# A change to a kernel

A Trainium2 kernel in raw Bass. Each change is traced through the code before it is run; then its result is given, and at the end why.

## The inputs

From the reference program:

~~~python
kernel_name = 'mk_conv_preact_d2_conv_nchw384_r2_e15f68'
~~~

The reference program's inputs, by name, type and shape:

~~~text
x: float32 [16, 192, 32, 32]
L0_conv_in_proj_w: float32 [844, 192]
L0_conv_conv_w: float32 [448, 1, 3, 3]
L0_conv_conv_b: float32 [448]
L0_conv_dt_bias: float32 [12]
L0_conv_A_log: float32 [12]
L0_conv_D: float32 [12]
L0_conv_norm_w: float32 [384]
L0_conv_norm_b: float32 [384]
L0_conv_out_proj_w: float32 [192, 384]
L1_conv_W_proj: float32 [416, 192]
L1_conv_b_proj: float32 [416]
L1_conv_A_log: float32 [192, 16]
L1_conv_D: float32 [192]
L1_conv_dt_bias: float32 [192]
L1_conv_W_out: float32 [192, 192]
L1_conv_b_out: float32 [192]
~~~

## The kernel

This version passes the check below. Parts that the changes do not touch are left out, as marked.

~~~python
from contextlib import ExitStack
import concourse.bass as bass
from concourse import mybir
ALU = mybir.AluOpType
ACT = mybir.ActivationFunctionType
F32 = mybir.dt.float32
BF16 = mybir.dt.bfloat16
AX_X = mybir.AxisListType.X
P = 128
B, C, H, W = 16, 192, 32, 32
L = H * W
Q = 128
NCH = L // Q
CB_ = C - P
GROUP = 6
NG = C // GROUP
GEPS = 1e-5
LEPS = 1e-5
DI = 384
NS = 32
NH = 12
HD = 32
XM = DI // P
CONVD = DI + 2 * NS
PROJ0 = 2 * DI + 2 * NS + NH
ZD = DI + NH
HPB = 4
NRB = NH // HPB
MASKED = -1e30
S1 = 16
PROJ1 = 2 * C + 2 * S1
DG = P // S1
NDG = C // DG
HALF = L // 2
CPH = HALF // Q
UNITS = 2 * NDG
SLOTS = UNITS
# ... lines 38 to 50 stand in the diff
MID = 1
P1_TILES = (("dA", 0), ("xdB", 0), ("xdB", 1), ("xA", 0), ("B", 0), ("C", 0), ("dA", 1), ("xA", 1), ("B", 1), ("C", 1))
EARLY = 6
RING = 4
MID_STORE_AT = 8
YQ = 2
YG = NDG // YQ
class Signal:
    def __init__(self, sem, per_image):
        self.sem, self.per_image = sem, per_image
    def at(self, n, k):
        return n * self.per_image + k
# ... lines 63 to 69 left out
def build(nc, scratch, x_d, inw_d, cw_d, cb_d, dtb_d, alog0_d, d0_d, nw_d, nb_d, outw_d,
          wp_d, bp_d, alog1_d, d1_d, dtb1_d, wo_d, bo_d, out_d):
    with ExitStack() as ctx:
        def sb(name, shape, dt=F32):
            return ctx.enter_context(nc.sbuf_tensor(name, shape, dt))
        def sem(name):
            return ctx.enter_context(nc.semaphore(name))
        def sig(name, per_image):
            return Signal(sem(name), per_image)
# ... lines 79 to 85 stand in the diff
        P1_BANKS = (3, 4, 5, 6, 7, 0, 5, 6, 7, 5)
        ident = sb("ident", [P, P])
        identb = sb("identb", [P, P], BF16)
        upper = sb("upper", [P, P])
        ones = sb("ones", [P, P])
# ... lines 91 to 95 left out
        wt0a = sb("wt0a", [P, PROJ0])
        wt0b = sb("wt0b", [CB_, PROJ0])
        wo0 = sb("wo0", [P, XM, C])
        wt1a = sb("wt1a", [P, WCOLS])
        wt1b = sb("wt1b", [CB_ + 2, WCOLS])
# ... lines 101 to 106 stand in the diff
        aneg0 = sb("aneg0", [P, NH])
        dcol = sb("dcol", [P, XM])
        diagd = sb("diagd", [P, XM, P])
        nwc = sb("nwc", [P, XM])
        nbc = sb("nbc", [P, XM])
        aneg1 = sb("aneg1", [P, NDG])
        d1c = sb("d1c", [P, 2])
        boc = sb("boc", [P, 2])
# ... lines 115 to 126 left out
        cpad = [sb(f"cpad{m}", [P, H + 2, W + 2]) for m in range(XM)]
        bcpad = sb("bcpad", [P, H // 2 + 2, W + 2])
        xs = [sb(f"xs{m}", [P, L]) for m in range(XM)]
        bcacc = sb("bcacc", [P, HALF])
        bs = sb("bs", [NS, L])
        cs_ = sb("cs_", [NS, L])
# ... lines 133 to 143 left out
        xtok = sb("xtok", [P, 2, DI + NS])
        cbt = sb("cbt", [P, 2, Q])
        att = sb("att", [P, 2, NH, Q])
        xw = sb("xw", [P, 2, DI])
        state = sb("state", [NS, DI])
# ... lines 149 to 154 left out
        yzt = sb("yzt", [P, 2, XM, Q])
        x1a = [sb(f"x1a{p}", [P, L]) for p in range(2)]
        x1b = [sb(f"x1b{p}", [CB_, L]) for p in range(2)]
        xcm = [sb(f"xcm{p}", [P, 3, HALF]) for p in range(2)]
        brep = [sb(f"brep{p}", [P, L]) for p in range(2)]
        crep = [sb(f"crep{p}", [P, L]) for p in range(2)]
        delta = sb("delta", [P, 3, HALF])
        u1 = sb("u1", [P, 3, HALF])
        drep = sb("drep", [P, RING, HALF])
        urep = sb("urep", [P, RING, HALF])
        decay = sb("decay", [P, 2, HALF])
        hst = sb("hst", [P, 3, HALF])
# ... lines 167 to 174 stand in the diff
        s_const = sem("constants_made")
        s_pool = sem("pool_constants")
        s_wload = sem("weights_loaded")
        s_wps = sem("weight_transposed")
        s_wev = sem("weight_copied")
        s_prep = sem("weights_prepared")
# ... lines 181 to 189 left out
        fill_copied = sig("fill_copied", FILLS)
        conv_done = sig("conv_done", len(CONV_GROUPS))
        silu_done = sig("silu_done", 2 * XM + 4)
# ... lines 193 to 208 left out
        row_ps = sig("row_ps", NCH * NRB)
        row_exp = sig("row_exp", NCH * NRB)
# ... lines 211 to 228 left out
        p1_copied = sig("p1_copied", 10)
# ... lines 230 to 236 left out
        delta_read = [sig(f"delta_read{k}", 16 * UNITS // RING) for k in range(RING)]
        u_read = [sig(f"u_read{k}", 16 * UNITS // RING) for k in range(RING)]
        w_made = sig("w_made", UNITS)
        decay_ready = sig("decay_ready", UNITS)
        scanned = sig("scanned", UNITS)
        carried = sig("carried", NDG)
        hc_ready = sig("hc_ready", UNITS)
# ... lines 244 to 252 stand in the diff
        dve_mid_steps = sig("dve_mid_steps", DVE_MID_STEPS)
        act_mid_steps = sig("act_mid_steps", ACT_MID_STEPS)
        block = ctx.enter_context(nc.Block())
        def bc(ap, shape):
            return ap.to_broadcast(shape)
        def chunk_at(s, stage):
            c, odd = divmod(s - SSD_AT - stage, 2)
# ... lines 260 to 268 left out
        nat0 = attv[:, 0:7 * C].rearrange("p (r c) -> p r c", c=C)
        nato = attv[:, 7 * C:11 * C].rearrange("p (r c) -> p r c", c=DI)
        natp = attv[:, 11 * C:15 * C].rearrange("p (r c) -> p r c", c=C)
        natw = y0[:, 0, :].rearrange("p (r c) -> p r c", c=C)
        jobs = []
        for r in range(7):
            n = min(P, PROJ0 - r * P)
            parts = [(0, n, r * P if r < 3 else ZD + (r - 3) * P)]
            if r == 6:
                parts = [(0, 2 * NS, ZD + DI), (2 * NS, NH, DI)]
            for c0, kn, dst in ((0, P, wt0a), (P, CB_, wt0b)):
                jobs.append((nat0[0:n, r, c0:c0 + kn], n, kn, [(dst[0:kn, d:d + w], s, w) for s, w, d in parts]))
        for r in range(2):
            n = P if r == 0 else CB_
            for m in range(XM):
                jobs.append((nato[0:n, r, m * P:(m + 1) * P], n, P, [(wo0[:, m, r * P:r * P + n], 0, n)]))
        for r in range(4):
            n = min(P, PROJ1 - r * P)
            for c0, kn, dst in ((0, P, wt1a), (P, CB_, wt1b)):
                outs = [(dst[0:kn, r * P:r * P + n], 0, n)]
                if r == 1:
                    outs = [(dst[0:kn, P:P + CB_], 0, CB_), (dst[0:kn, COL_D:COL_D + CB_], CB_, CB_)]
                if r == 2:
                    outs = [(dst[0:kn, COL_D + CB_:COL_D + P], 0, CB_), (dst[0:kn, COL_DB:COL_DB + CB_], CB_, CB_)]
                if r == 3:
                    outs = [(dst[0:kn, d:d + P].rearrange("p (n d) -> p n d", d=DG), s0, S1) for s0, d in ((0, COL_B), (S1, COL_C))]
# ... lines 295 to 306 left out
        def _(sp):
            n = [0]
            def load(dst, src):
                sp.dma_start(dst, src, allow_slow_non_contiguous=True).then_inc(s_wload, 16)
                n[0] += 1
            def load_x(k):
                sp.dma_start(xa[:, :], x_d[k, 0:P, :]).then_inc(x_loaded.sem, 16)
                sp.dma_start(xb[:, :], x_d[k, P:C, :]).then_inc(x_loaded.sem, 16)
# ... lines 315 to 325 left out
            for h in range(2):
                load(cw[h * 2 * NS:(h + 1) * 2 * NS, XM, :], cw_d[DI:CONVD, :])
                load(cb[h * 2 * NS:(h + 1) * 2 * NS, XM:XM + 1], cb_d[DI:CONVD].rearrange("(p a) -> p a", a=1))
# ... lines 329 to 336 left out
            load(d1c[:, 0:1], d1_d[0:P].rearrange("(p a) -> p a", a=1))
            for h in range(2):
                load(d1c[h * CB_:(h + 1) * CB_, 1:2], d1_d[P:C].rearrange("(p a) -> p a", a=1))
            sp.wait_ge(s_const, 1)
            load(boc[:, 0:1], bo_d[0:P].rearrange("(p a) -> p a", a=1))
            load(boc[0:CB_, 1:2], bo_d[P:C].rearrange("(p a) -> p a", a=1))
            bp = bp_d.rearrange("(a n) -> a n", a=1)
            for d, s0, w in ((0, 0, C), (COL_D, C, P), (COL_DB, C + P, CB_)):
                load(wt1b[CB_:CB_ + 1, d:d + w], bp[:, s0:s0 + w])
            load(bbc[CB_:CB_ + 1, :], bp[:, 2 * C:2 * C + 2 * S1])
# ... lines 347 to 349 left out
            def keep(par, which, src, piece, done):
                if piece == MID:
                    for h in range(2):
                        sp.dma_start(scratch[par, which, P:C, h * HALF:(h + 1) * HALF],
                                     src[h * CB_:(h + 1) * CB_, MID, :]).then_inc(done.sem, 16)
                else:
                    h = piece // 2
                    sp.dma_start(scratch[par, which, 0:P, h * HALF:(h + 1) * HALF], src[:, piece, :]).then_inc(done.sem, 16)
            def read_repeated(b, i, par, prev):
                hf, g = i // NDG, i % NDG
                if i == 0:
                    sp.wait_ge(kept_first.sem, kept_first.at(b, 16 * 6))
                elif i >= RING or prev:
                    sp.wait_ge(scanned.sem, scanned.at(b, i - RING + 1))
                for which, (dst, read) in enumerate(((drep, delta_read), (urep, u_read))):
                    if which == 1 and i == NDG - 1:
                        sp.wait_ge(kept_second.sem, kept_second.at(b, 16 * 2))
                    src = scratch[par, which, g * DG:(g + 1) * DG, hf * HALF:(hf + 1) * HALF]
# ... lines 368 to 375 stand in the diff
                        if s == MID_STORE_AT:
                            sp.wait_ge(delta_ready.sem, delta_ready.at(b, 2))
                            keep(par, 0, delta, 2, kept_second)
                            sp.wait_ge(u1_second.sem, u1_second.at(b, 1))
                            keep(par, 1, u1, 2, kept_second)
                        read_repeated(b, s, par, end)
                    if load_next and s == PRE_AT + RING:
                        sp.wait_ge(x1_ready.sem, x1_ready.at(b + 1, 2 * NCH))
                        load_x(b + 2)
                if first:
                    sp.wait_ge(delta_ready.sem, delta_ready.at(b + 1, 1))
                    for piece in (0, MID):
                        keep(1 - par, 0, delta, piece, kept_first)
                    sp.wait_ge(u1_first.sem, u1_first.at(b + 1, 1))
                    for piece in (0, MID):
# ... lines 391 to 393 left out
            with sp.Fori(0, (B - 4) // 2) as i:
# ... lines 395 to 400 left out
            sp.wait_ge(stored.sem, B * 32)
        @block.gpsimd
        def _(pool):
# ... lines 404 to 409 left out
            nc.gpsimd.memset(boc[:, :], 0.0).then_inc(s_const, 1)
            pool.wait_ge(s_const, 1)
            made_before(nc.gpsimd.memset(xnb[CB_:CB_ + 2, :], 1.0))
            for t in (ident, identb, maskneg):
# ... lines 414 to 436 left out
            pool.wait_ge(s_prep, PREPS)
# ... lines 438 to 440 left out
            def scaled_x(n, c):
# ... lines 442 to 446 left out
                nc.gpsimd.tensor_tensor(xw[:, c % 2, :].rearrange("p (h d) -> p h d", d=HD),
                                        xtok[:, c % 2, 0:DI].rearrange("p (h d) -> p h d", d=HD),
                                        bc(wend[:, c, :].unsqueeze(2), [P, NH, HD]), ALU.mult).then_inc(xw_ready.sem, 1)
            def attention(n, c, h0, h1):
                pool.wait_ge(row_exp.sem, row_exp.at(n, NRB * c + h1 // HPB))
                pool.wait_ge(cbt_copied.sem, cbt_copied.at(n, c + 1))
                a = att[:, c % 2, h0:h1, :]
                nc.gpsimd.tensor_tensor(a, a, bc(cbt[:, c % 2, :].unsqueeze(1), [P, h1 - h0, Q]),
                                        ALU.mult).then_inc(att_ready.sem, 1)
# ... lines 456 to 475 left out
            def second_half(n, s, par):
                if s == 4:
                    pool.wait_ge(delta_ready.sem, delta_ready.at(n, 2))
                    nc.gpsimd.tensor_tensor(u1[:, 2, :], delta[:, 2, :], xcm[par][:, 2, :], ALU.mult).then_inc(u1_second.sem, 1)
            def states_by_c(n, i, par, prev):
                hf = i // NDG
                pool.wait_ge(scanned.sem, scanned.at(n, i + 1))
                if i == 0:
                    pool.wait_ge(p1_copied.sem, p1_copied.at(n, EARLY))
                if i == NDG:
                    pool.wait_ge(p1_copied.sem, p1_copied.at(n, 10))
                if i >= 2 or prev:
                    pool.wait_ge(y_sum_ps.sem, y_sum_ps.at(n, i - 1))
                nc.gpsimd.tensor_tensor(hc[:, i % 2, :], hst[:, i % 3, :], crep[par][:, hf * HALF:(hf + 1) * HALF],
                                        ALU.mult).then_inc(hc_ready.sem, 1)
# ... lines 491 to 503 left out
        def _(act):
            nc.scalar.preload_act_table_set(EXP_LN)
            for j, (_, n, kn, outs) in enumerate(jobs):
                act.wait_ge(s_wps, j + 1)
                for dst, s, w in outs:
# ... lines 509 to 511 left out
                    nc.scalar.copy(dst, src).then_inc(s_wev, 1)
# ... lines 513 to 518 left out
            act.wait_ge(s_prep, PREPS)
            def copy_fill(n, k):
                ps = bank[FILL_BANKS[k % 3]]
                act.wait_ge(fill_ps.sem, fill_ps.at(n, k + 1))
                if k == 6:
                    ins = nc.scalar.copy(dtx[:, :, :].rearrange("p c h -> p (c h)"), ps[:, 0:NCH * NH])
                elif k == 4:
                    ins = nc.scalar.copy(bcpad[:, 1:17, 1:W + 1], ps[:, :].rearrange("p (r w) -> p r w", w=W))
                elif k == 5:
                    nc.scalar.copy(bcpad[0:64, 17, 1:W + 1], ps[0:64, 0:W])
                    ins = nc.scalar.copy(bcpad[64:P, 0, 1:W + 1], ps[64:P, 0:W])
                else:
                    m, h = FILL_TILES[k]
                    ins = nc.scalar.copy(cpad[m][:, 1 + 16 * h:17 + 16 * h, 1:W + 1],
                                         ps[:, :].rearrange("p (r w) -> p r w", w=W))
                ins.then_inc(fill_copied.sem, 1)
            def exp_rows(n, c, r):
                act.wait_ge(row_ps.sem, row_ps.at(n, NRB * c + r + 1))
# ... lines 537 to 540 left out
                for k in range(HPB):
                    h = HPB * r + k
                    ins = nc.scalar.activation(att[:, c % 2, h, :], bank[ROW_BANKS[r]][:, k * Q:(k + 1) * Q], ACT.Exp,
                                               bias=ncs[:, c, h:h + 1])
                ins.then_inc(row_exp.sem, 1)
            def first_block(n, s, step, par, last, again):
                for k, at in enumerate(FILL_AT):
                    if s == at + 1:
                        copy_fill(n, k)
                if s == 10:
# ... lines 551 to 553 left out
                    act.wait_ge(dte_ready.sem, dte_ready.at(n, 1))
                    nc.scalar.activation(dtl[:, :, :], dte[:, :, :], ACT.Ln, bias=1.0).then_inc(dtl_ready.sem, 1)
                if s == 12:
                    act.wait_ge(csum_ready.sem, csum_ready.at(n, 1))
# ... lines 558 to 576 stand in the diff
                    if c >= 2:
                        act.wait_ge(o0_ps.sem, o0_ps.at(n, c - 1))
                    for m in range(XM):
                        ins = nc.scalar.activation(yzt[:, c % 2, m, :], bank[B_CBT][:, (m + 1) * Q:(m + 2) * Q],
                                                   ACT.Identity, bias=nbc[:, m:m + 1], scale=nwc[:, m:m + 1])
# ... lines 582 to 587 left out
                if c >= 0:
# ... lines 589 to 593 left out
                    nc.scalar.copy(xtok[:, c % 2, :], bank[B_XY][:, 0:DI + NS]).then_inc(xt_copied.sem, 1)
                    act.wait_ge(cb_ps.sem, cb_ps.at(n, c + 1))
                    if c >= 2:
                        act.wait_ge(att_ready.sem, att_ready.at(n, 2 * (c - 1)))
                    nc.scalar.copy(cbt[:, c % 2, :], bank[B_CBT][:, 0:Q]).then_inc(cbt_copied.sem, 1)
                for k in range(EARLY):
                    if s == PRE_AT + P1_AT[k] + 1:
# ... lines 601 to 612 stand in the diff
                if what == "xdB":
                    rows_h = slice(h * CB_, (h + 1) * CB_)
                    nc.scalar.copy(xcm[par][rows_h, MID, :], ps[0:CB_, :])
                    nc.scalar.copy(delta[rows_h, MID, :], ps[CB_:P, :]).then_inc(p1_copied.sem, 1)
                else:
                    dst = {"dA": delta[:, PIECE[h], :], "xA": xcm[par][:, PIECE[h], :],
                           "B": brep[par][:, h * HALF:(h + 1) * HALF], "C": crep[par][:, h * HALF:(h + 1) * HALF]}[what]
                    nc.scalar.copy(dst, ps[:, :]).then_inc(p1_copied.sem, 1)
            def softplus_parts(n, h, step):
                cc = slice(0, 2) if h == 0 else slice(2, 3)
                act.wait_ge(p1_copied.sem, p1_copied.at(n, 3 if h == 0 else EARLY + 1))
# ... lines 624 to 627 left out
                nc.scalar.activation(sp_l[:, cc, :], sp_e[:, cc, :], ACT.Ln, bias=1.0).then_inc(spl_ready.sem, 1)
# ... lines 629 to 636 left out
                        copy_projected(n, k, par, False, False)
            def copy_y(n, q, prev):
                hf, k = q // YQ, q % YQ
                act.wait_ge(y_sum_ps.sem, y_sum_ps.at(n, YG * (q + 1)))
                if q == 0 and prev:
# ... lines 642 to 651 stand in the diff
                        first_block(b + 1, s, step, 1 - par, scan, end)
                    if scan:
                        read = delta_read[s % RING]
                        act.wait_ge(read.sem, read.at(b, 16 * (s // RING + 1)))
                        if s >= 2 or end:
                            act.wait_ge(scanned.sem, scanned.at(b, s - 1))
                        g = s % NDG
                        nc.scalar.activation(decay[:, s % 2, :], drep[:, s % RING, :], ACT.Exp,
                                             scale=aneg1[:, g:g + 1]).then_inc(decay_ready.sem, 1)
                        if 2 <= s < NDG + 2:
                            act.wait_ge(scanned.sem, scanned.at(b, s - 1))
                            nc.scalar.copy(carry[:, s - 2:s - 1], hst[:, (s - 2) % 3, HALF - 1:HALF]).then_inc(carried.sem, 1)
                        for q in range(2 * YQ - 1):
                            if s == YG * (q + 1) + 2:
                                copy_y(b, q, end)
# ... lines 667 to 672 stand in the diff
        def _(dve):
            dve.wait_ge(s_const, 2)
            nc.vector.tensor_reduce(sel[:, :], ident[:, :].rearrange("p (n d) -> p d n", d=DG), AX_X, ALU.add).then_inc(s_prep, 1)
            dve.wait_ge(s_wload, 16 * NLOADS)
# ... lines 677 to 682 stand in the diff
            def channel_stats(t, k, n, h):
                return nc.vector.bn_stats(st[0:n, k, h, :], t[:, h * HALF:(h + 1) * HALF])
            def channel_moments():
                nc.vector.memset(spare[:, :], 0.0)
                nc.vector.bn_aggr(mv[:, 0, :], st[:, 0, :, :].rearrange("p a s -> p (a s)")).then_inc(stats_ready.sem, 1)
                nc.vector.bn_aggr(mv[0:CB_, 1, :], st[0:CB_, 1, :, :].rearrange("p a s -> p (a s)")).then_inc(stats_ready.sem, 1)
            def group_deviation(n, g, step):
                dve.wait_ge(gmean_ps.sem, gmean_ps.at(n, g + 1))
                step(nc.vector.tensor_scalar(gm[:, :], bank[3][:, 0:2], 1.0 / GROUP, None, ALU.mult))
                step(nc.vector.tensor_tensor(gd[:, :], mv[:, :, 0], gm[:, :], ALU.subtract))
                step(nc.vector.tensor_tensor(gd[:, :], gd[:, :], gd[:, :], ALU.mult))
                nc.vector.tensor_tensor(gq[:, :], gd[:, :], mv[:, :, 1], ALU.add).then_inc(gdev_ready.sem, 1)
            def group_variance(n, g):
                dve.wait_ge(gvar_ps.sem, gvar_ps.at(n, g + 1))
                nc.vector.tensor_scalar(gv[:, :], bank[4][:, 0:2], 1.0 / GROUP, GEPS, ALU.mult, ALU.add).then_inc(gve_ready.sem, 1)
            def normalise_groups(n, g, ta, tb):
                dve.wait_ge(grstd_ready.sem, grstd_ready.at(n, g + 1))
                nc.vector.tensor_scalar(xna[:, :], ta, gm[:, 0:1], gr[:, 0:1], ALU.subtract, ALU.mult).then_inc(xn_ready.sem, 1)
                nc.vector.tensor_scalar(xnb[0:CB_, :], tb, gm[0:CB_, 1:2], gr[0:CB_, 1:2],
                                        ALU.subtract, ALU.mult).then_inc(xn_ready.sem, 1)
# ... lines 703 to 711 stand in the diff
                if t == 0:
                    ins = nc.vector.tensor_scalar(accv, win, cw[:, m, 0:1], None, ALU.mult)
                else:
                    ins = nc.vector.scalar_tensor_tensor(accv, win, cw[:, m, t:t + 1], accv, ALU.mult, ALU.add)
                if t < 8:
                    step(ins)
                else:
                    ins.then_inc(conv_done.sem, 1)
            def softplus(v, e, l, u, out, step):
                step(nc.vector.tensor_scalar(u, e, 1.0, None, ALU.add))
                step(nc.vector.scalar_tensor_tensor(u, u, -1.0, e, ALU.add, ALU.subtract))
                step(nc.vector.tensor_tensor(u, l, u, ALU.subtract))
                return nc.vector.scalar_tensor_tensor(out, v, 0.0, u, ALU.max, ALU.add)
            def carry_state(n, c, step):
                sv = state[:, :].rearrange("p (h d) -> p h d", d=HD)
                dve.wait_ge(state_ps.sem, state_ps.at(n, c + 1))
                if c == 0:
                    nc.vector.tensor_copy(state[:, :], bank[B_STATE][0:NS, 0:DI]).then_inc(state_ready.sem, 1)
                    return
                step(nc.vector.tensor_tensor(sv, sv, bc(cexp[0:NS, 1, c, :].unsqueeze(2), [NS, NH, HD]), ALU.mult))
                nc.vector.tensor_tensor(state[:, :], state[:, :], bank[B_STATE][0:NS, 0:DI], ALU.add).then_inc(state_ready.sem, 1)
            def from_state(n, c):
                dve.wait_ge(inter_ps.sem, inter_ps.at(n, c))
                nc.vector.tensor_tensor(yint[:, c % 2, :].rearrange("p (h d) -> p h d", d=HD),
                                        bank[B_STATE][:, 0:DI].rearrange("p (h d) -> p h d", d=HD),
                                        bc(cexp[:, 0, c, :].unsqueeze(2), [P, NH, HD]), ALU.mult).then_inc(yint_ready.sem, 1)
            def chunk_output(n, c, step):
# ... lines 739 to 743 left out
                else:
                    dve.wait_ge(yint_ready.sem, yint_ready.at(n, c))
                    ins = nc.vector.tensor_tensor(y0[:, c % 2, :], yint[:, c % 2, :], bank[B_XY][:, 0:DI], ALU.add)
# ... lines 747 to 751 left out
                nc.vector.tensor_scalar(lve[:, c % 2:c % 2 + 1], lmv[:, c % 2, 1:2], LEPS, None, ALU.add).then_inc(lve_ready.sem, 1)
            def normalise(n, c):
                dve.wait_ge(lrs_ready.sem, lrs_ready.at(n, c + 1))
                nc.vector.tensor_scalar(y0[:, c % 2, :], y0[:, c % 2, :], lmv[:, c % 2, 0:1], lrs[:, c % 2:c % 2 + 1],
                                        ALU.subtract, ALU.mult).then_inc(ynorm_ready.sem, 1)
            def gate(n, c):
# ... lines 758 to 760 left out
                nc.vector.tensor_tensor(yz, yz, bank[B_GATE][:, 0:DI], ALU.mult).then_inc(gated.sem, 1)
            def residual(n, c, par):
                dve.wait_ge(o0_ps.sem, o0_ps.at(n, c + 1))
                t = slice(c * Q, (c + 1) * Q)
                nc.vector.tensor_tensor(x1a[par][:, t], bank[B_OUT][:, 0:Q], xa[:, t], ALU.add).then_inc(x1_ready.sem, 1)
                nc.vector.tensor_tensor(x1b[par][:, t], bank[B_OUT][0:CB_, Q:2 * Q], xb[:, t], ALU.add).then_inc(x1_ready.sem, 1)
            def first_block_soon(n, s, step, par, last, again):
# ... lines 768 to 775 left out
                if s == 9:
                    dve.wait_ge(fill_copied.sem, fill_copied.at(n, 7))
                    nc.vector.tensor_tensor(dtx[:, :, :], dtx[:, :, :], bc(dtb[:, :].unsqueeze(1), [P, NCH, NH]),
                                            ALU.add).then_inc(dtx_ready.sem, 1)
                if s == 11:
                    dve.wait_ge(dtl_ready.sem, dtl_ready.at(n, 1))
                    step(softplus(dtx[:, :, :], dte[:, :, :], dtl[:, :, :], dtu[:, :, :], dt0[:, :, :], step))
                    nc.vector.tensor_tensor(da0[:, :, :], dt0[:, :, :], bc(aneg0[:, :].unsqueeze(1), [P, NCH, NH]),
                                            ALU.mult).then_inc(da_ready.sem, 1)
# ... lines 785 to 790 left out
                if s == 13:
# ... lines 792 to 794 left out
                    nc.vector.tensor_tensor(wend[:, :, :], wend[:, :, :], dt0[:, :, :], ALU.mult).then_inc(wend_ready.sem, 1)
# ... lines 796 to 821 left out
            def first_block_later(n, s, step, par, again):
# ... lines 823 to 829 left out
                if 0 <= s - CONV_AT < len(TAPS):
                    for k in range(sum(TAPS[:s - CONV_AT]), sum(TAPS[:s - CONV_AT + 1])):
                        conv_tap(n, k, step)
                c = chunk_at(s, SSD_LAST)
                if c in (CPH - 1, NCH - 1):
                    h = c // CPH
                    dve.wait_ge(x1_ready.sem, x1_ready.at(n, 2 * (c + 1)))
                    channel_stats(x1a[par], 0, P, h)
                    ins = channel_stats(x1b[par], 1, CB_, h)
# ... lines 839 to 843 left out
                if s == PRE_AT + 8:
                    dve.wait_ge(delta_ready.sem, delta_ready.at(n, 1))
                    dve.wait_ge(p1_copied.sem, p1_copied.at(n, 4))
                    nc.vector.tensor_tensor(u1[:, 0:2, :], delta[:, 0:2, :], xcm[par][:, 0:2, :], ALU.mult).then_inc(u1_first.sem, 1)
            def softplus_piece(n, h, step):
                cc = slice(0, 2) if h == 0 else slice(2, 3)
# ... lines 850 to 852 left out
            def inputs(b, i, par):
                hf = i // NDG
                if i == 0:
                    dve.wait_ge(p1_copied.sem, p1_copied.at(b, EARLY))
                if i == NDG:
                    dve.wait_ge(p1_copied.sem, p1_copied.at(b, 10))
                read = u_read[i % RING]
                dve.wait_ge(read.sem, read.at(b, 16 * (i // RING + 1)))
                w = urep[:, i % RING, :]
                nc.vector.tensor_tensor(w, w, brep[par][:, hf * HALF:(hf + 1) * HALF], ALU.mult).then_inc(w_made.sem, 1)
            def scan_unit(n, i, prev):
# ... lines 864 to 867 left out
                    dve.wait_ge(hc_ready.sem, hc_ready.at(n, i - 2))
                    if 3 <= i < NDG + 3:
                        dve.wait_ge(carried.sem, carried.at(n, i - 2))
                if hf:
# ... lines 872 to 899 stand in the diff
                        if end:
                            scan_unit(b - 1, UNITS - 1, False)
                    elif scan:
                        scan_unit(b, s - 1, end)
                    if scan:
# ... lines 905 to 914 stand in the diff
            passes(dve, run)
        @block.tensor
        def _(pe):
            pe.wait_ge(s_const, 2)
            pe.wait_ge(s_wload, 16 * NLOADS)
            for j, (src, n, kn, outs) in enumerate(jobs):
                if j >= 8:
                    pe.wait_ge(s_wev, copies[j - 8])
                nc.tensor.transpose(bank[j % 8][0:kn, 0:n], src, ident[0:n, 0:n]).then_inc(s_wps, 1)
            pe.wait_ge(s_prep, PREPS)
            pe.wait_ge(s_wev, copies[-1] + 2)
            def mm(out, lhsT, rhs, start, stop):
                return nc.tensor.matmul(out, lhsT, rhs, start=start, stop=stop, skip_group_check=True)
            def group_sum(out, stats):
                for m in range(2):
                    mm(out[:, m:m + 1], ga[:, m * P:(m + 1) * P], stats[0], True, False)
                    ins = mm(out[:, m:m + 1], gb[:, m * P:(m + 1) * P], stats[1], False, True)
# ... lines 932 to 938 left out
            def fill(n, k):
# ... lines 940 to 942 left out
                if k >= 3:
                    pe.wait_ge(fill_copied.sem, fill_copied.at(n, k - 2))
                if k == 6:
                    for c in range(NCH):
                        t = slice(c * Q, (c + 1) * Q)
                        o = ps[:, c * NH:(c + 1) * NH]
                        mm(o, xna[:, t], wt0a[:, DI:ZD], True, False)
                        ins = mm(o, xnb[0:CB_, t], wt0b[:, DI:ZD], False, True)
                elif k in (4, 5):
                    w0 = ZD + DI
                    for h, (t0, w) in enumerate(((0, HALF), (HALF, HALF)) if k == 4 else ((HALF, W), (HALF - W, W))):
                        o = ps[64 * h:64 * (h + 1), 0:w]
                        mm(o, wt0a[:, w0:w0 + 2 * NS], xna[:, t0:t0 + w], True, False)
# ... lines 956 to 963 left out
            def rows(n, c, r):
# ... lines 965 to 969 left out
                mm(ps[:, :].rearrange("p (h q) -> p h q", q=Q), identb[:, :],
                   bc(maskneg[:, :].unsqueeze(1), [P, HPB, Q]), False, True).then_inc(row_ps.sem, 1)
            def transposed_x(n, c):
                t = slice(c * Q, (c + 1) * Q)
                if c == CPH:
                    pe.wait_ge(silu_done.sem, silu_done.at(n, 2 * XM + 4))
# ... lines 976 to 979 left out
                nc.tensor.transpose(bank[B_XY][:, DI:DI + NS], bs[:, t], ident[0:NS, 0:NS]).then_inc(xt_ps.sem, 1)
            def b_by_c(n, c):
# ... lines 982 to 986 left out
                mm(bank[B_CBT][:, 0:Q], bs[:, t], cs_[:, t], True, True).then_inc(cb_ps.sem, 1)
            def own_state(n, c):
# ... lines 989 to 991 left out
                mm(bank[B_STATE][0:NS, 0:DI], xtok[:, c % 2, DI:DI + NS], xw[:, c % 2, :], True, True).then_inc(state_ps.sem, 1)
            def from_state(n, c):
                pe.wait_ge(state_ready.sem, state_ready.at(n, c))
                mm(bank[B_STATE][:, 0:DI], cs_[:, c * Q:(c + 1) * Q], state[:, :], True, True).then_inc(inter_ps.sem, 1)
# ... lines 996 to 1036 left out
            def first_block(n, s, again):
                if s == 1:
                    if again is not None:
                        pe.wait_ge(p1_copied.sem, p1_copied.at(n - 1, EARLY))
# ... lines 1041 to 1043 left out
                for k, at in enumerate(FILL_AT):
                    if s == at:
                        if k == 0 and again is not None:
                            pe.wait_ge(p1_copied.sem, p1_copied.at(n - 1, 10))
                        fill(n, k)
                if s == 11:
                    pe.wait_ge(da_ready.sem, da_ready.at(n, 1))
                    pe.wait_ge(fill_copied.sem, fill_copied.at(n, FILLS))
                    w = NCH * NH
                    mm(bank[B_CSUM][:, 0:w], upper[:, :], da0[:, :, :].rearrange("p c h -> p (c h)"), True, True)
                    mm(bank[B_CSUM][:, w:2 * w], ones[:, :], da0[:, :, :].rearrange("p c h -> p (c h)"), True, True).then_inc(cs_ps.sem, 1)
                c = chunk_at(s, 0)
                if c >= 0:
                    if c == 0:
                        pe.wait_ge(silu_done.sem, silu_done.at(n, XM + 4))
                        pe.wait_ge(csum_ready.sem, csum_ready.at(n, 1))
                    b_by_c(n, c)
                    if c >= 1:
                        pe.wait_ge(row_exp.sem, row_exp.at(n, NRB * c - 1))
# ... lines 1063 to 1068 left out
                if c >= 0:
                    if c >= 1:
                        from_state(n, c)
                    pe.wait_ge(row_exp.sem, row_exp.at(n, NRB * c + 1))
# ... lines 1073 to 1076 left out
                if c >= 0:
                    if c >= 1:
                        pe.wait_ge(row_exp.sem, row_exp.at(n, NRB * c))
                    rows(n, c, 2)
                if s == PRE_AT + 1:
                    group_means(n, 1)
                if s == PRE_AT + 2:
                    group_variances(n, 1)
                for k in range(EARLY):
# ... lines 1086 to 1091 stand in the diff
                o = bank[P1_BANKS[k]]
                c0 = {"xA": 0, "xdB": P, "dA": COL_D, "B": COL_B, "C": COL_C}[what]
                t = slice(h * HALF, (h + 1) * HALF)
                mm(o[:, :], wt1a[:, c0:c0 + P], xna[:, t], True, False)
                mm(o[:, :], wt1b[:, c0:c0 + P], xnb[:, t], False, True).then_inc(p1_ps.sem, 1)
            def second_half(n, s):
                if s == 0:
                    pe.wait_ge(p1_copied.sem, p1_copied.at(n, EARLY))
# ... lines 1100 to 1103 left out
                if s == 2:
                    pe.wait_ge(p1_copied.sem, p1_copied.at(n, EARLY + 1))
                    project(n, EARLY + 3)
            def sum_states(n, i, prev):
                g = i % YG
                if g == 0:
                    q = i // YG
                    if q:
                        pe.wait_ge(y1_copied.sem, y1_copied.at(n, q))
                    elif prev:
                        pe.wait_ge(y1_copied.sem, y1_copied.at(n - 1, 2 * YQ))
                pe.wait_ge(hc_ready.sem, hc_ready.at(n, i + 1))
                for c in range(CPH):
# ... lines 1117 to 1164 stand in the diff
        ("L0_conv_D", (NH,)), ("L0_conv_norm_w", (DI,)), ("L0_conv_norm_b", (DI,)),
        ("L0_conv_out_proj_w", (C, DI)), ("L1_conv_W_proj", (PROJ1, C)), ("L1_conv_b_proj", (PROJ1,)),
        ("L1_conv_A_log", (C, S1)), ("L1_conv_D", (C,)), ("L1_conv_dt_bias", (C,)),
        ("L1_conv_W_out", (C, C)), ("L1_conv_b_out", (C,))]
def kernel(**inputs):
# ... lines 1170 to 1179 left out
    args.append(nc.dram_tensor("out_0_dram", (B, C, L), _mybir.dt.float32, kind="ExternalOutput").ap())
    scratch = nc.dram_tensor("scratch", (2, 2, C, L), _mybir.dt.float32, kind="Internal").ap()
    build(nc, scratch, *args)
    r = _run(nc, [arrays], core_ids=[0])
    return r.results[0]["out_0_dram"].reshape(B, C, H, W)
~~~

## The check

Each version is built for the chip and then run in the instruction-level simulator with its race detector on. The run must end, and the outputs must be finite and agree with the reference within bounds. A version can fail by a data race, a semaphore race, a deadlock, NaN or inf, wrong values, a read of memory that it has not written, or a refusal by the build. The simulator fills memory that was never written with NaN and refuses most reads of bytes that still belong to an earlier tile.

## Change 1, to the kernel above

~~~diff
--- before.py
+++ after.py
@@ -38,13 +38,13 @@
 FILLS = 9
 FILL_AT = (4, 4, 5, 5, 6, 6, 7, 9, 9)
 CONV_AT = 6
-TAPS = (5, 5, 5, 5, 5, 5, 5, 3, 6, 3, 3, 3, 3, 3, 3, 1)
+TAPS = (6, 6, 6, 6, 6, 6, 5, 5, 4, 3, 3, 3, 4)
 CONV_GROUPS = ((0, 0), (1, 0), (3, 0), (2, 0), (0, 1), (1, 1), (2, 1))
-SSD_AT = 15
+SSD_AT = 14
 SSD_LAST = 9
 PRE_AT = SSD_AT + 2 * (NCH - 1) + SSD_LAST
 P1_AT = (4, 4, 5, 5, 6, 7)
-TAIL_AT = 6
+END_AT = (31, 4)
 COL_DB, COL_D, COL_B, COL_C = C, 2 * P, 2 * C, 2 * C + P
 WCOLS = 2 * C + 2 * P
 PIECE = (0, 2)
@@ -79,7 +79,7 @@
         bank = [ctx.enter_context(nc.psum_tensor(f"bank{i}", [P, 512], F32)) for i in range(8)]
         B_GATE, B_OUT, B_YSUM = 0, 1, 2
         B_XY, B_CBT, B_STATE = 3, 4, 5
-        B_YT = 0
+        B_YT, B_LAST = 6, 7
         FILL_BANKS = (3, 4, 5)
         B_CSUM = 3
         ROW_BANKS = (6, 6, 7)
@@ -101,6 +101,8 @@
         bbc = sb("bbc", [CB_ + 1, 2 * S1])
         wo1a = sb("wo1a", [P, C])
         wo1b = sb("wo1b", [P, C])
+        wod1a = sb("wod1a", [P, C])
+        wod1b = sb("wod1b", [P, C])
         cw = sb("cw", [P, XM + 1, 9])
         cb = sb("cb", [P, XM + 1])
         dtb = sb("dtb", [P, NH])
@@ -167,8 +169,8 @@
         carry = sb("carry", [P, NDG])
         hc = sb("hc", [P, 2, HALF])
         y1 = sb("y1", [P, NCH, C])
-        y1ta = sb("y1ta", [P, 2, Q])
-        y1tb = sb("y1tb", [P, 2, Q])
+        y1ta = xw[:, 0, 0:2 * Q].rearrange("p (k q) -> p k q", q=Q)
+        y1tb = xw[:, 1, 0:2 * Q].rearrange("p (k q) -> p k q", q=Q)
         attv = att[:, :, :, :].rearrange("p a h q -> p (a h q)")
         sp_e = attv[:, 0:3 * HALF].rearrange("p (c d) -> p c d", d=HALF)
         sp_l = attv[:, 3 * HALF:6 * HALF].rearrange("p (c d) -> p c d", d=HALF)
@@ -244,9 +246,10 @@
         y_sum_ps = sig("y_sum_ps", UNITS)
         y1_copied = sig("y1_copied", 2 * YQ)
         y1t_ps = sig("y1t_ps", NCH)
-        y1t_made = sig("y1t_made", NCH)
+        y1t_copied = sig("y1t_copied", NCH)
+        x1_ps = sig("x1_ps", NCH)
         o1_ps = sig("o1_ps", NCH)
-        out_ready = sig("out_ready", 2 * NCH)
+        out_ready = sig("out_ready", NCH)
         stored = sig("stored", 32)
         dve_steps = sig("dve_steps", DVE_STEPS)
         act_steps = sig("act_steps", ACT_STEPS)
@@ -368,8 +371,8 @@
                     sp.dma_start(dst[:, i % RING, :], bc(src.unsqueeze(0), [S1, DG, HALF])).then_inc(read[i % RING].sem, 16)
             def traffic(b, par, scan, end, first, load_next):
                 for s in range(SLOTS):
-                    if end and s == TAIL_AT + NCH + RING:
-                        sp.wait_ge(out_ready.sem, out_ready.at(b - 1, 2 * NCH))
+                    if end and s == END_AT[1] + CPH + RING + 1:
+                        sp.wait_ge(out_ready.sem, out_ready.at(b - 1, NCH))
                         sp.dma_start(out_d[b - 1, 0:P, :], x1a[1 - par][:, :]).then_inc(stored.sem, 16)
                         sp.dma_start(out_d[b - 1, P:C, :], x1b[1 - par][:, :]).then_inc(stored.sem, 16)
                     if scan:
@@ -558,19 +561,6 @@
                     nc.scalar.activation(lndt[:, :, :], lndt[:, :, :], ACT.Ln).then_inc(lndt_ready.sem, 1)
                     nc.scalar.activation(cexp[:, :, :, :], csum[:, :, :, :], ACT.Exp).then_inc(cexp_ready.sem, 1)
                     nc.scalar.activation(wend[:, :, :], wend[:, :, :], ACT.Exp).then_inc(wexp_ready.sem, 1)
-                if s in SILU_AT:
-                    half = SILU_AT.index(s)
-                    act.wait_ge(conv_done.sem, conv_done.at(n, (4, 7)[half]))
-                    for m in range(XM):
-                        v = xs[m][:, half * HALF:(half + 1) * HALF]
-                        nc.scalar.activation(v, v, ACT.Silu, bias=cb[:, m:m + 1]).then_inc(silu_done.sem, 1)
-                    if half == 0:
-                        for h in range(2):
-                            for k, dst in enumerate((bs, cs_)):
-                                r = 64 * h + NS * k
-                                nc.scalar.activation(dst[:, h * HALF:(h + 1) * HALF], bcacc[r:r + NS, :], ACT.Silu,
-                                                     bias=cb[r:r + NS, XM:XM + 1]).then_inc(silu_done.sem, 1)
-                    nc.scalar.preload_act_table_set(EXP_LN)
                 c = chunk_at(s, 6)
                 if c >= 0:
                     act.wait_ge(yt_ps.sem, yt_ps.at(n, c + 1))
@@ -601,12 +591,26 @@
                         copy_projected(n, k, par, last, again)
                 if s == PRE_AT + 6:
                     softplus_parts(n, 0, step)
+            def silu(n, s):
+                if s in SILU_AT:
+                    half = SILU_AT.index(s)
+                    act.wait_ge(conv_done.sem, conv_done.at(n, (4, 7)[half]))
+                    for m in range(XM):
+                        v = xs[m][:, half * HALF:(half + 1) * HALF]
+                        nc.scalar.activation(v, v, ACT.Silu, bias=cb[:, m:m + 1]).then_inc(silu_done.sem, 1)
+                    if half == 0:
+                        for h in range(2):
+                            for k, dst in enumerate((bs, cs_)):
+                                r = 64 * h + NS * k
+                                nc.scalar.activation(dst[:, h * HALF:(h + 1) * HALF], bcacc[r:r + NS, :], ACT.Silu,
+                                                     bias=cb[r:r + NS, XM:XM + 1]).then_inc(silu_done.sem, 1)
+                    nc.scalar.preload_act_table_set(EXP_LN)
             def copy_projected(n, k, par, last, again):
                 act.wait_ge(p1_ps.sem, p1_ps.at(n, k + 1))
                 if k == 0 and last:
                     act.wait_ge(kept_second.sem, kept_second.at(n - 1, 16 * 2))
                 if k == 0 and again:
-                    act.wait_ge(y1t_made.sem, y1t_made.at(n - 2, NCH))
+                    act.wait_ge(y1t_copied.sem, y1t_copied.at(n - 2, NCH))
                     act.wait_ge(hc_ready.sem, hc_ready.at(n - 2, UNITS))
                 what, h = P1_TILES[k]
                 ps = bank[P1_BANKS[k]]
@@ -642,10 +646,27 @@
                     act.wait_ge(y1t_ps.sem, y1t_ps.at(n - 1, NCH))
                 nc.scalar.copy(y1[:, CPH * hf:CPH * (hf + 1), k * YG * DG:(k + 1) * YG * DG],
                                bank[B_YSUM][:, 0:CPH * YG * DG].rearrange("p (c d) -> p c d", d=YG * DG)).then_inc(y1_copied.sem, 1)
+            def finish(n, s, h, par):
+                j = s - END_AT[h]
+                r = slice(h * CB_, (h + 1) * CB_)
+                if 0 <= j < CPH:
+                    k = CPH * h + j
+                    act.wait_ge(y1t_ps.sem, y1t_ps.at(n, k + 1))
+                    if k >= 2:
+                        act.wait_ge(o1_ps.sem, o1_ps.at(n, k - 1))
+                    nc.scalar.copy(y1ta[:, k % 2, :], bank[B_YT][:, 0:Q])
+                    nc.scalar.copy(y1tb[r, k % 2, :], bank[B_YT][r, Q:2 * Q]).then_inc(y1t_copied.sem, 1)
+                if 1 <= j <= CPH:
+                    k = CPH * h + j - 1
+                    act.wait_ge(o1_ps.sem, o1_ps.at(n, k + 1))
+                    t = slice(k * Q, (k + 1) * Q)
+                    nc.scalar.activation(x1a[par][:, t], bank[B_LAST][:, 0:Q], ACT.Identity, bias=boc[:, 0:1])
+                    nc.scalar.activation(x1b[par][:, t], bank[B_LAST][0:CB_, Q:2 * Q], ACT.Identity,
+                                         bias=boc[0:CB_, 1:2]).then_inc(out_ready.sem, 1)
             def run(b, par, scan, end, first):
                 step = Steps(act, act_steps, b + 1)
                 mid_step = Steps(act, act_mid_steps, b)
-                for s in range(SLOTS if scan or first else TAIL_AT + NCH + 1):
+                for s in range(SLOTS if scan or first else END_AT[1] + CPH + 1):
                     if scan:
                         second_half(b, s, par, mid_step)
                     if first:
@@ -667,6 +688,11 @@
                     if end:
                         if s == 2:
                             copy_y(b - 1, 2 * YQ - 1, False)
+                        finish(b - 1, s, 1, 1 - par)
+                    if scan:
+                        finish(b, s, 0, par)
+                    if first:
+                        silu(b + 1, s)
                 assert not first or step.done == ACT_STEPS, step.done
             passes(act, run)
         @block.vector
@@ -677,6 +703,8 @@
             for m in range(XM):
                 nc.vector.tensor_scalar(diagd[:, m, :], ident[:, :], dcol[:, m:m + 1], None, ALU.mult).then_inc(s_prep, 1)
             dve.wait_ge(s_wev, copies[-1] + 4)
+            nc.vector.tensor_scalar(wod1a[:, :], wo1a[:, :], d1c[:, 0:1], None, ALU.mult).then_inc(s_prep, 1)
+            nc.vector.tensor_scalar(wod1b[:, :], wo1b[:, :], d1c[:, 1:2], None, ALU.mult).then_inc(s_prep, 1)
             nc.vector.tensor_scalar(aneg0[:, :], aneg0[:, :], -1.0, None, ALU.mult).then_inc(s_prep, 1)
             nc.vector.tensor_scalar(aneg1[:, :], aneg1[:, :], -1.0, None, ALU.mult).then_inc(s_prep, 1)
             dve.wait_ge(s_prep, PREPS)
@@ -703,9 +731,9 @@
             def conv_tap(n, k, step):
                 o, t = k // 9, k % 9
                 m, h = CONV_GROUPS[o]
+                if t == 0 and h == 0:
+                    dve.wait_ge(fill_copied.sem, fill_copied.at(n, (2, 4, 9, 6)[m]))
                 image, acc = (cpad[m], xs[m][:, h * HALF:(h + 1) * HALF]) if m < XM else (bcpad, bcacc[:, :])
-                if t == 0:
-                    dve.wait_ge(fill_copied.sem, fill_copied.at(n, (2, 4, 6, 9)[min(o, 3)]))
                 r0 = h * H // 2 + t // 3
                 accv = acc.rearrange("p (r w) -> p r w", w=W)
                 win = image[:, r0:r0 + H // 2, t % 3:t % 3 + W]
@@ -872,28 +900,10 @@
                     dve.wait_ge(carried.sem, carried.at(n, g + 1))
                 nc.vector.tensor_tensor_scan(hst[:, i % 3, :], decay[:, i % 2, :], urep[:, i % RING, :],
                                              carry[:, g:g + 1] if hf else 0.0, ALU.mult, ALU.add).then_inc(scanned.sem, 1)
-            def with_skip(n, k, par):
-                h = k // CPH
-                t = slice((k % CPH) * Q, (k % CPH + 1) * Q)
-                r = slice(h * CB_, (h + 1) * CB_)
-                dve.wait_ge(y1t_ps.sem, y1t_ps.at(n, k + 1))
-                if k >= 2:
-                    dve.wait_ge(o1_ps.sem, o1_ps.at(n, k - 1))
-                nc.vector.scalar_tensor_tensor(y1ta[:, k % 2, :], xcm[par][:, PIECE[h], t], d1c[:, 0:1],
-                                               bank[B_YT][:, 0:Q], ALU.mult, ALU.add)
-                nc.vector.scalar_tensor_tensor(y1tb[r, k % 2, :], xcm[par][r, MID, t], d1c[r, 1:2],
-                                               bank[B_YT][r, Q:2 * Q], ALU.mult, ALU.add).then_inc(y1t_made.sem, 1)
-            def finish(n, k, par):
-                dve.wait_ge(o1_ps.sem, o1_ps.at(n, k + 1))
-                t = slice(k * Q, (k + 1) * Q)
-                nc.vector.scalar_tensor_tensor(x1a[par][:, t], bank[B_OUT][:, 0:Q], boc[:, 0:1], x1a[par][:, t],
-                                               ALU.add, ALU.add).then_inc(out_ready.sem, 1)
-                nc.vector.scalar_tensor_tensor(x1b[par][:, t], bank[B_OUT][0:CB_, Q:2 * Q], boc[0:CB_, 1:2], x1b[par][:, t],
-                                               ALU.add, ALU.add).then_inc(out_ready.sem, 1)
             def run(b, par, scan, end, first):
                 step = Steps(dve, dve_steps, b + 1)
                 mid_step = Steps(dve, dve_mid_steps, b)
-                for s in range(SLOTS if scan or first else TAIL_AT + NCH + 1):
+                for s in range(SLOTS if scan or first else END_AT[1] + CPH + 1):
                     if first:
                         first_block_soon(b + 1, s, step, 1 - par, scan, end)
                     if s == 0:
@@ -905,10 +915,6 @@
                         inputs(b, s, par)
                         if s == 3:
                             softplus_piece(b, 1, mid_step)
-                    if end and 0 <= s - TAIL_AT < NCH:
-                        with_skip(b - 1, s - TAIL_AT, 1 - par)
-                    if end and 0 <= s - TAIL_AT - 1 < NCH:
-                        finish(b - 1, s - TAIL_AT - 1, 1 - par)
                     if first:
                         first_block_later(b + 1, s, step, 1 - par, end)
                 assert not first or step.done == DVE_STEPS, step.done
@@ -1086,6 +1092,8 @@
                     if s == PRE_AT + P1_AT[k]:
                         if k == 0:
                             pe.wait_ge(xn_ready.sem, xn_ready.at(n, 4))
+                            if again is not None:
+                                pe.wait_ge(out_ready.sem, out_ready.at(n - 1, CPH))
                         project(n, k)
             def project(n, k):
                 what, h = P1_TILES[k]
@@ -1117,48 +1125,67 @@
                     o = c * YG * DG + g * DG
                     ins = mm(bank[B_YSUM][:, o:o + DG], hc[:, i % 2, c * Q:(c + 1) * Q], sel[:, :], True, True)
                 ins.then_inc(y_sum_ps.sem, 1)
+            def finish(n, s, h, par):
+                j = s - END_AT[h]
+                r = slice(h * CB_, (h + 1) * CB_)
+                if 0 <= j < CPH:
+                    k = CPH * h + j
+                    if j == 0:
+                        pe.wait_ge(y1_copied.sem, y1_copied.at(n, YQ * (h + 1)))
+                    if k >= 1:
+                        pe.wait_ge(y1t_copied.sem, y1t_copied.at(n, k))
+                    nc.tensor.transpose(bank[B_YT][:, 0:P], y1[:, k, 0:P], ident[:, :])
+                    mm(bank[B_YT][r, Q:2 * Q], y1[:, k, P:C], ident[:, :], True, True).then_inc(y1t_ps.sem, 1)
+                if 1 <= j <= CPH:
+                    k = CPH * h + j - 1
+                    pe.wait_ge(y1t_copied.sem, y1t_copied.at(n, k + 1))
+                    if k >= 1:
+                        pe.wait_ge(out_ready.sem, out_ready.at(n, k))
+                    t = slice((j - 1) * Q, j * Q)
+                    tt = slice(k * Q, (k + 1) * Q)
+                    tiles = [(bank[B_LAST][0:w, m * Q:(m + 1) * Q], slice(m * P, m * P + w)) for m, w in enumerate((P, CB_))]
+                    for (o, c), x1 in zip(tiles, (x1a, x1b)):
+                        w = c.stop - c.start
+                        ins = mm(o, ident[0:w, 0:w], x1[par][:, tt], w == P, False)
+                    ins.then_inc(x1_ps.sem, 1)
+                    for o, c in tiles:
+                        mm(o, wod1a[:, c], xcm[par][:, PIECE[h], t], False, False)
+                        mm(o, wo1a[:, c], y1ta[:, k % 2, :], False, False)
+                    pe.wait_ge(x1_ps.sem, x1_ps.at(n, k + 1))
+                    for o, c in tiles:
+                        mm(o, wod1b[r, c], xcm[par][r, MID, t], False, False)
+                        ins = mm(o, wo1b[r, c], y1tb[r, k % 2, :], False, True)
+                    ins.then_inc(o1_ps.sem, 1)
             def run(b, par, scan, end, first):
-                for s in range(SLOTS if scan or first else TAIL_AT + NCH + 1):
+                for s in range(SLOTS if scan or first else END_AT[1] + CPH + 1):
                     if s < 3:
                         if end:
                             sum_states(b - 1, UNITS - 3 + s, False)
                     elif scan:
                         sum_states(b, s - 3, end)
                     if end:
-                        k = s - TAIL_AT
-                        if k == 0:
-                            pe.wait_ge(y1_copied.sem, y1_copied.at(b - 1, 2 * YQ))
-                        if 0 <= k < NCH:
-                            h = k // CPH
-                            if k >= 1:
-                                pe.wait_ge(y1t_made.sem, y1t_made.at(b - 1, k))
-                            nc.tensor.transpose(bank[B_YT][:, 0:P], y1[:, k, 0:P], ident[:, :])
-                            mm(bank[B_YT][h * CB_:(h + 1) * CB_, Q:2 * Q], y1[:, k, P:C], ident[:, :], True, True).then_inc(y1t_ps.sem, 1)
-                        if 1 <= k <= NCH:
-                            h = (k - 1) // CPH
-                            pe.wait_ge(y1t_made.sem, y1t_made.at(b - 1, k))
-                            if k >= 2:
-                                pe.wait_ge(out_ready.sem, out_ready.at(b - 1, 2 * (k - 1)))
-                            for m, w in enumerate((P, CB_)):
-                                o = bank[B_OUT][0:w, m * Q:(m + 1) * Q]
-                                mm(o, wo1a[:, m * P:m * P + w], y1ta[:, (k - 1) % 2, :], True, False)
-                                ins = mm(o, wo1b[h * CB_:(h + 1) * CB_, m * P:m * P + w],
-                                         y1tb[h * CB_:(h + 1) * CB_, (k - 1) % 2, :], False, True)
-                            ins.then_inc(o1_ps.sem, 1)
+                        if scan and s == END_AT[1]:
+                            pe.wait_ge(p1_copied.sem, p1_copied.at(b, 10))
+                        finish(b - 1, s, 1, 1 - par)
+                        if s == SSD_AT:
+                            pe.wait_ge(out_ready.sem, out_ready.at(b - 1, NCH))
                     if scan:
+                        if first and s == END_AT[0]:
+                            pe.wait_ge(row_exp.sem, row_exp.at(b + 1, NRB * NCH))
+                        finish(b, s, 0, par)
                         second_half(b, s)
                     if first:
                         first_block(b + 1, s, end if scan else None)
             passes(pe, run)
 EXP_LN = "natural_log_exp_and_others"
 NLOADS = 57
-PREPS = 6
+PREPS = 8
 DVE_STEPS = 95
 ACT_STEPS = 2
 DVE_MID_STEPS = 3
 ACT_MID_STEPS = 1
 FILL_TILES = {0: (0, 0), 1: (0, 1), 2: (1, 0), 3: (1, 1), 7: (2, 0), 8: (2, 1)}
-SILU_AT = (14, 22)
+SILU_AT = (12, 19)
 TINY = 1.1754944e-38
 _INS = [("x", (B, C, L)), ("L0_conv_in_proj_w", (PROJ0, C)), ("L0_conv_conv_w", (CONVD, 9)),
         ("L0_conv_conv_b", (CONVD,)), ("L0_conv_dt_bias", (NH,)), ("L0_conv_A_log", (NH,)),
~~~

### Trace

**Step 1. The diff, hunk by hunk.**
- Constants: `TAPS` has 13 entries, `SSD_AT` is 14, so `PRE_AT` = 14+14+9 = 37. `END_AT = (31, 4)` replaces `TAIL_AT`.
- Banks: `B_YT` 0→6, new `B_LAST` 7 replaces bank 1 for the last projection.
- New `wod1a`, `wod1b`; `y1ta`, `y1tb` become views of `xw`.
- Signals: `y1t_made`→`y1t_copied`, new `x1_ps`, `out_ready` counts 8 per image.
- SP: output store at slot 4+4+4+1 = 13, waiting for 8.
- ACT: silu moves to the end of the slot (12, 19); `copy_projected` waits on `y1t_copied`; new `finish`.
- DVE: two prep products; fill wait keyed by `m`; `with_skip` and `finish` removed.
- PE: new `finish` with skip and residual matmuls; waits at slots 4, 14, 31 and before the first projection. `PREPS` 8.

**Step 2. Convolution schedule.** The taps sum to 36+10+4+9+4 = 63 = 7×9. Slot 6 runs taps 0–5, slot 9 runs 18–23, slot 11 runs 30–35, slot 18 runs 59–62. Four groups finish in slot 11 and seven in slot 18, so silu at 12 and 19 waits on earlier slots. Fill waits are `(2, 4, 9, 6)[m]`: fills 0,1 are `cpad[0]`, 2,3 `cpad[1]`, 4,5 `bcpad`, 7,8 `cpad[2]`. Each is right, and an `h == 1` group follows its `h == 0` wait on the same queue. Could group (2,0), tap 27 in DVE slot 10, deadlock? It needs ACT's slot-10 `copy_fill`, which opens ACT's `first_block` and needs PE's slot-9 fills. Those need fill counts 5 and 6. No cycle among these.

**Step 3. Silu against the first chunk.** PE `c == 0` at slot 14 waits for `silu_done` 7, made in ACT slot 12. Chunk 4 starts at slot 22 and needs all 10, made in slot 19. `csum_ready` is already waited for by ACT in slot 12. Both have slack.

**Step 4. Preparation and space.** `sel` 1 + `diagd` 3 + new 2 + `aneg` 2 = 8 = `PREPS`. The products read `wo1a`, `wo1b` after `copies[-1] + 4`, and `d1c` after `16 * NLOADS`. Each partition scale is its input channel's D; `d1c[:,1]` holds channels 128–191 on both halves, as `wo1b[r]` needs. Space changes by +1536 − 2048 bytes per partition: it shrinks.

**Step 5. `finish` by hand, first half.** Slot 31: PE waits `y1_copied` 2 (ACT slot 26), transposes chunk 0 into bank 6; ACT copies it and sets `y1t_copied` 1. Slot 32: PE waits 1, transposes chunk 1, waits 1 again, then fills bank 7 and sets `o1_ps` 1; ACT copies chunk 1, waits `o1_ps` 1, writes `x1a`, `x1b`, `out_ready` 1. Slot 33: PE's bank 7 part waits `out_ready` 1, made in ACT slot 32; ACT's copy of chunk 2 waits `o1_ps` 1 before reusing parity 0. Slot 35: chunk 3 only, `out_ready` 4. Second half, slot 4: `y1_copied` 4 from ACT slot 2, `y1t_copied` 4. Slot 8 ends at 8; the 9-slot drain pass reaches it. PE slot s depends on ACT slot s−1, and ACT slot s on PE slot s. No loop inside `finish`.

**Step 6. Accumulation in bank 7.** The `x1a` matmul has start true (`w == P`) and clears the whole 2 KiB bank on four quadrants. `x1b`, at columns 128–255, has start false. Does it add to stale data? The Trainium skill's PSUM page says a matmul overwrites where the bit is clear, so it overwrites. Later matmuls add. The sum is x1 + Wo·D·x + Wo·y, and the Identity activation adds `boc`: the old arithmetic.

Row tiles remain. `x1b` uses rows 0–63; for h=1 `wod1b[r]` uses rows 64–127 in the same bank. The skill calls concurrent writes from different row tiles a collision. `pe.wait_ge(x1_ps.sem, x1_ps.at(n, k + 1))` makes the former complete first, and the next chunk's start waits for `out_ready`. Operand bases agree: `wod1b[r]`, `xcm[par][r]`, `wo1b[r]`, `y1tb[r]` all start at 0 or at 64.

**Step 7. Banks 6 and 7 against other users.** Rows of image b+1 use 6,6,7; PE at slot 31 waits `row_exp` 24, all of them. The early projections to 6 and 7 (slots 42, 43) follow `out_ready.at(n - 1, CPH)` with n−1 = b, count 4. Late projections k=7, 8 use 6 and 7 in slots 0–2; PE waits `p1_copied.at(b, 10)` at slot 4. The unchanged fill code waits for that same count at slot 4, so it is reachable there. The rows at slot 14 follow `out_ready.at(b - 1, NCH)`. In the last scan no rows exist and the slot-4 and slot-14 waits cover both banks.

Could slot 31 deadlock? The last chunk starts at slot 28, and its rows must be issued by slot 30. The stage numbers for rows 1 and 2 stand in left-out lines. ACT runs `first_block` before its own `finish`, so exponentials even in ACT slot 31 would serve. Nothing printed shows a cycle.

**Step 8. `xw` shared with `y1ta`, `y1tb`.** Who still uses `xw` at slot 31? `from_state(7)` waits `state_ready` 7, which needs `own_state` through chunk 6. The block holding it waits `row_exp` NRB·c+1 before a later row, and all 24 rows precede the transpose whose `y1t_ps` ACT awaits. PE completes matmuls in order, so those reads are over. Whether chunk 7 makes an `xw` at all is left out; no printed line needs a state after the last chunk. The next writer is Pool's chunk 0 of the next pass: `scaled_x` reads `xtok`, copied by ACT after PE's chunk-0 transposes, which follow PE's slot-14 wait for `out_ready` 8. By then every `y1ta` read is complete. Between slots 35 and 4 no printed line writes `xw`.

**Step 9. `xcm`, `x1`, `y1`.** PE now reads `xcm` after `y1t_copied`, so ACT's wait on `y1t_copied.at(n - 2, NCH)` alone looks too weak for the overwrite. ACT itself waited for `o1_ps` 8 of that image in slot 8, long before slot 42; its program order closes this. Piece 2 of `xcm` was copied by ACT before the `y1t_copied` that PE awaits. PE's read of `x1a` follows `xn_ready` 4 from the same DVE queue that wrote it. ACT's overwrite follows `o1_ps`, after the identity matmul. DVE's reads of `x1` for normalising precede `xn_ready`. `copy_y` for q=2 at slot 38 writes chunks 4–7 while `finish` used 0–3; q=0 waits `y1t_ps` 8.

**Step 10. Store.** SP slot 13 waits `out_ready` 8 from ACT slot 8, which needs loads SP issued by slot 8. The `stored` wait before the next residual lies in left-out lines; the DMA read of `x1a` it must guard is not new.

**Step 11. Weighing.** No fault follows from the printed lines. The riskiest new access is ACT's write into `xw` at slot 31; the row and state waits before `y1t_ps` close it for chunks 0–6, and the slot-14 `out_ready` wait closes the return. The remaining doubt is unseen stages near slot 31, as a race or a deadlock. The forecast is a pass.

Verdict before the run: it passes the check (chance of passing: 85 in 100).

### Result

The version passed the check.

## Why change 1 passed

A near version failed with a data race:

~~~text
PsumBankConflict: PSUM bank conflict (core 0): PE WRITE(bank6) and the earlier Activation READ(bank6) both use PSUM bank 6, partitions 0-31, and nothing orders them: the earlier instruction is Activation instruction #434 and engine PE is only synchronized with Activation instructions through #426.
Prior Instruction I-3507 : ACT Activation out=[dt.float32@att_set+2432:[[3072, 128], [1, 128]]] in=[dt.float32@bank6_set+384:[[512, 128], [1, 128]], dt.float32@ncs_set+91:[[96, 128], [1, 1]], 1, 0] func=ActivationFunctionType.Exp  update:S[row_exp]++1
[cut]
~~~

From that version to this one:

~~~diff
--- before.py
+++ after.py
@@ -1093,4 +1093,6 @@
                         if k == 0:
                             pe.wait_ge(xn_ready.sem, xn_ready.at(n, 4))
+                            if again is not None:
+                                pe.wait_ge(out_ready.sem, out_ready.at(n - 1, CPH))
                         project(n, k)
             def project(n, k):
@@ -1163,8 +1165,13 @@
                         sum_states(b, s - 3, end)
                     if end:
+                        if scan and s == END_AT[1]:
+                            pe.wait_ge(p1_copied.sem, p1_copied.at(b, 10))
                         finish(b - 1, s, 1, 1 - par)
+                        if s == SSD_AT:
+                            pe.wait_ge(out_ready.sem, out_ready.at(b - 1, NCH))
                     if scan:
+                        if first and s == END_AT[0]:
+                            pe.wait_ge(row_exp.sem, row_exp.at(b + 1, NRB * NCH))
                         finish(b, s, 0, par)
-                    if scan:
                         second_half(b, s)
                     if first:
~~~

The easiest place to break is PSUM bank 6. `ROW_BANKS = (6, 6, 7)` has ACT reading rows 0 and 1 of image b+1 there, and the new `B_YT` = 6 makes PE transpose image b into it from slot 31.

In the near version, `finish(b, s, 0, par)` starts with only the `y1_copied` wait, met by ACT's slot-26 copy. The named ACT read decodes as chunk 7, head 7: `ncs_set+91` = 7×12+7, and `bank6_set+384` = 3×128. It is the last activation of row 1 and carries the `row_exp` increment to 23. PE's last row waits are 22 (`NRB * c + 1`) and 21 (`NRB * c`), and row 2 uses bank 7, so nothing orders PE after 23. The part of the message printed here does not name PE's write; by `B_YT`, `P1_BANKS` and `ROW_BANKS` the next PE write to bank 6 after that row is the slot-31 transpose.

The passing version has `pe.wait_ge(row_exp.sem, row_exp.at(b + 1, NRB * NCH))`, which is 24, just before `finish`. The other waits, `p1_copied` 10 at slot 4, `out_ready` 8 at slot 14 and `out_ready` 4 before the projections, guard the remaining sharing of banks 6 and 7. Failures without those alone are not run.

The rule, two engines on one PSUM bank and quadrant need ordering, is in the Trainium skill's PSUM page and in the message.

The trace in hindsight. The forecast was right. Step 7 decided it: "PE at slot 31 waits `row_exp` 24, all of them" names the wait against this read, which the near version lacks. Step 11 ranked ACT's write into `xw` as riskiest; the failure shown was on bank 6, already closed in step 7. Left-out lines carried part of step 7 (row stages and late projections), step 8 (whether chunk 7 makes an `xw`, the Pool's order) and step 10 (the `stored` wait). In the simulator the pass settles the doubts about a deadlock at slot 31 and a race on `xw`. It settles nothing about the chip.

To carry over. When a change moves a matmul or transpose output to a PSUM bank that another stage still uses, find the last ACT or VectorE read of that bank and check that PE waits for that read's own count or a later one that covers it, not only for an earlier one.
